# A change to a kernel

A Trainium2 kernel in raw Bass. Each change is traced through the code before it is run; then its result is given, and at the end why.

## The inputs

From the reference program:

~~~python
kernel_name = 'mk_prb_d1_jaxref_r4_3da668'
~~~

The reference program's inputs, by name, type and shape:

~~~text
L0_attn_x: float32 [4, 1024, 256]
L0_attn_gamma: float32 [256]
L0_attn_W_qkv: float32 [256, 3072]
L0_attn_W_gates: float32 [256, 16]
L0_attn_b_gates: float32 [16]
L0_attn_W_out: float32 [1024, 256]
L0_ffn_wqkv: float32 [2, 256, 1536]
L0_ffn_q_scale: float32 [2, 64]
L0_ffn_k_scale: float32 [2, 64]
L0_ffn_wo: float32 [2, 512, 256]
L0_ffn_ln_g: float32 [2, 256]
L0_ffn_ln_b: float32 [2, 256]
L0_ffn_w1: float32 [2, 256, 1364]
L0_ffn_b1: float32 [2, 1364]
L0_ffn_w2: float32 [2, 682, 256]
L0_ffn_b2: float32 [2, 256]
~~~

## The kernel

This version passes the check below. Parts that the changes do not touch are left out, as marked.

~~~python
from contextlib import ExitStack
import numpy as np
from concourse import mybir
F32 = mybir.dt.float32
F32R = mybir.dt.float32r
ALU = mybir.AluOpType
ACT = mybir.ActivationFunctionType
AXIS = mybir.AxisListType
P = 128
D = 256
CT = D // P
DH = 64
SEQ = 1024
BATCH = 4
TILES = 4
CHUNK = TILES * P
HALVES = SEQ // CHUNK
CHUNKS = BATCH * HALVES
PAIRS = 4
GROUP = 2 * PAIRS
GC = GROUP * DH
UNITS = 2 * PAIRS
HI, LO = 0, 1
PASSES = ((HI, HI), (HI, LO), (LO, HI))
MASKED = -1e30
VALUE, ZERO, VALUE_2 = range(3)
A_HEADS, A_WINDOW = 16, 64
A_GROUPS = A_HEADS // GROUP
A_INNER = A_HEADS * DH
def numbered(steps, sizes):
    first, n = {}, 0
    for step in steps:
        if step[0] in sizes:
# ... lines 34 to 36 left out
class Count:
    def __init__(self, sem, before, steps, sizes, unit=1, credit=0):
        self.sem, self.unit, self.credit = sem, unit, credit
        self.first0, self.before = numbered(before, sizes)
        self.first, self.each = numbered(steps, sizes)
    def number(self, it, step, i=0):
        return (self.first0 if it is None else self.first)[step] + i
    def past(self, it, step, i=0):
        return self.upto(it, self.number(it, step, i))
    def upto(self, it, n):
        if it is None:
            return self.credit + self.unit * (n + 1)
        return it * (self.unit * self.each) + (self.credit + self.unit * (self.before + n + 1))
def fill_steps(steps, sizes):
    return [(step, i) for step in steps if step[0] in sizes for i in range(sizes[step[0]])]
def key_tiles(half):
    for kt in range(-1 if half else 0, TILES):
# ... lines 54 to 73 stand in the diff
        minus_half = sb("minus_half", [P, TILES])
        x_tok = sb("x_tok", [P, TILES, D])
        xT = sb("xT", [P, 2, CT, CHUNK], F32R)
        q = sb("q", [P, A_GROUPS, PAIRS, CHUNK])
        o = sb("o", [P, A_GROUPS, 2, PAIRS, CHUNK], F32R)
        kT = sb("kT", [P, PAIRS, A_WINDOW + CHUNK])
# ... lines 80 to 87 stand in the diff
        mean_var = sb("mean_var", [P, TILES, 2])
        rstd = sb("rstd", [P, TILES])
        sumsq = sb("sumsq", [P, TILES])
# ... lines 91 to 144 stand in the diff
        hi_taken = count("hi_taken", highs)
        emptied = count("emptied", {kind: n for kind, n in fills.items() if kind not in wholes})
        copied = count("copied", wholes, credit=1)
        fills_before, fills_in = fill_steps(before, fills), fill_steps(steps, fills)
        def vacated(it, n):
            step, i = (fills_before if it is None else fills_in)[n]
            taken = copied if step[0] in wholes else emptied
            return taken.sem, taken.past(it, step, i)
# ... lines 153 to 159 stand in the diff
        o_emptied = count("o_emptied", {"values": 1}, credit=1)
        x_loaded = count("x_loaded", {"load_x": 1}, unit=16)
        bn_done = count("bn_done", {"norm_stats": 1})
        aggregated = count("aggregated", {"norm_stats": 1})
# ... lines 164 to 176 left out
        keys_back = count("keys_back", {"keys_back": 1}, unit=16, credit=1)
        y_loaded = count("y_loaded", {"load_y": 1}, unit=16)
        y_stored = count("y_stored", {"load_y": 1}, unit=16, credit=1)
        consts_loaded = nc.alloc_semaphore("a_consts_loaded")
        staged = [nc.alloc_semaphore(f"a_staged{i}") for i in range(3)]
        stage_hi_taken = nc.alloc_semaphore("a_stage_hi_taken")
        stage_emptied = nc.alloc_semaphore("a_stage_emptied")
        dve_carried, sp_carried, pool_carried = (nc.alloc_semaphore(f"a_{name}_carried") for name in ("dve", "sp", "pool"))
        zero_rows_ready = nc.alloc_semaphore("a_zero_rows_ready")
        zero_rows_stored = nc.alloc_semaphore("a_zero_rows_stored")
        exponent_ready = nc.alloc_semaphore("a_exponent_ready")
        zeroed = nc.alloc_semaphore("a_zeroed")
        CONSTS = 4
        pieces = []
        pieces.append((w_gates.rearrange("(c p) n -> p c n", p=P), wgate[:, HI], wgate[:, LO]))
# ... lines 192 to 201 left out
                return stages[i % 3][:, 0:shape[1]]
            return stages[i % 3][:, 0:shape[1] * shape[2]].rearrange("p (c n) -> p c n", n=shape[2])
        def prepared(it, h):
# ... lines 205 to 212 stand in the diff
            col = (2 * pair + head) * DH
            return values_of(half, group, tile)[:, col:col + DH]
        def like(source, place):
            if len(place.shape) == 2:
                return source[:]
            return source[:].rearrange("p (a b d) -> p a b d", a=place.shape[1], b=place.shape[2])
        block = ctx.enter_context(nc.Block())
# ... lines 220 to 226 stand in the diff
                sp.sem_inc(each.sem, 1)
            def load_x(it, h):
                if it is not None:
                    sp.wait_ge(filled.sem, filled.past(it, ("transpose_x", h - 1), CT - 1) if h else filled.upto(it, -1))
                sequence, half = prepared(it, h)
                sp.dma_start(x_tok[:], tokens_of(x, sequence, half)).then_inc(x_loaded.sem, 16)
            def store_normed(it, h):
                sp.wait_ge(x_normed.sem, x_normed.past(it, ("norm_apply", h)))
                sequence, half = prepared(it, h)
                sp.dma_start(tokens_of(normed, sequence, half, ahead=1), x_tok[:]).then_inc(normed_stored.sem, 16)
# ... lines 237 to 247 left out
            with sp.Fori(0, BATCH) as it:
                for step in steps:
# ... lines 250 to 254 left out
                    elif kind == "load_y":
                        sp.wait_ge(y_stored.sem, y_stored.upto(it, a - 1))
                        sp.sem_inc(sp_carried, 1)
                        sp.dma_start(y_tok[:], tokens_of(x, it, a)).then_inc(y_loaded.sem, 16)
                    elif kind == "keep_keys":
                        sp.wait_ge(copied.sem, copied.past(it, ("project_qk", a), 1) if a >= PAIRS else copied.upto(it, -1))
                        sp.sem_inc(sp_carried, 1)
                        sp.wait_ge(keys_kept.sem, keys_kept.upto(it, keys_kept.number(it, step) - 1))
# ... lines 263 to 274 stand in the diff
        @block.gpsimd
        def _(pool):
# ... lines 277 to 282 stand in the diff
            def rms_power(it, h):
                pool.wait_ge(ms_ready.sem, ms_ready.past(it, ("rms_scale", h)))
                nc.gpsimd.tensor_tensor(rms[:], rms[:], minus_half[:], ALU.pow).then_inc(rms_ready.sem, 1)
# ... lines 286 to 294 stand in the diff
                        power(it, a)
# ... lines 296 to 312 stand in the diff
        def _(pe):
            def take_bank(it, n):
                if n >= 3:
                    pe.wait_ge(*vacated(it, n - 3))
                elif it is not None:
                    pe.wait_ge(emptied.sem, emptied.upto(it, -1))
                    pe.wait_ge(copied.sem, copied.upto(it, -1))
                return bank[n % 3]
            def products(out, lhs, rhs, tiles):
                order = [(c, a, b) for c in range(tiles) for a, b in PASSES]
                for i, (c, a, b) in enumerate(order):
                    last = nc.tensor.matmul(out, lhs(c, a), rhs(c, b), start=(i == 0), stop=(i == len(order) - 1))
                return last
            def transpose_x(it, h):
                pe.wait_ge(x_ready.sem, x_ready.past(it, ("rms_apply", h)))
# ... lines 328 to 332 left out
            def gates(it, h):
# ... lines 334 to 339 left out
            def project_qk(it, a):
                k, pair = divmod(a, PAIRS)
                _, group = half_group(k)
                if k % A_GROUPS == 0 and pair == 0:
                    pe.wait_ge(emptied.sem, emptied.past(it, ("transpose_x", k // A_GROUPS - 1), CT - 1))
                for which in (0, 1):
                    out = take_bank(it, filled.number(it, ("project_qk", a), which))
                    col = which * A_INNER + (group * PAIRS + pair) * P
                    products(out[:], lambda c, part: wqkv[:, part, c, col:col + P], lambda c, part: xT[:, part, c, :],
                             CT).then_inc(filled.sem, 1)
            pe.wait_ge(consts_loaded, 16 * CONSTS)
            transpose_x(None, HALVES - 1)
            pe.wait_ge(stage_emptied, 5)
# ... lines 353 to 355 left out
            pe.wait_ge(stage_emptied, len(pieces))
            pe.wait_ge(zeroed, 1)
            with pe.Fori(0, BATCH) as it:
                for kind, a in steps:
# ... lines 360 to 413 stand in the diff
                        gates(it, a)
        def high_targets(it, kind, a):
            assert kind == "transpose_x"
            return [(lambda part, c=c: xT[:, part, c, :]) for c in range(CT)]
        def whole_targets(kind, a):
            if kind == "project_qk":
                k, pair = divmod(a, PAIRS)
# ... lines 421 to 430 stand in the diff
            act.sem_inc(copied.sem, 1)
            def take_high(it, kind, a):
                for i, place in enumerate(high_targets(it, kind, a)):
                    n = filled.number(it, (kind, a), i)
                    act.wait_ge(filled.sem, filled.upto(it, n))
                    nc.scalar.activation(place(HI), like(bank[n % 3], place(HI)), ACT.Copy).then_inc(hi_taken.sem, 1)
            def take_whole(it, kind, a):
                for i, place in enumerate(whole_targets(kind, a)):
# ... lines 439 to 444 stand in the diff
                    if it is not None or t:
                        act.wait_ge(squared.sem, squared.upto(it, squared.number(it, ("rms_sum", h), t) - 1))
                    nc.scalar.activation(square[:], x_tok[:, t, :], ACT.Square, accum_out=sumsq[:, t:t + 1]).then_inc(squared.sem, 1)
            def gates(it, h):
                act.wait_ge(gate_biased.sem, gate_biased.past(it, ("gates", h)))
                nc.scalar.activation(gate_in[:], gate_in[:], ACT.Exp, scale=-1.0).then_inc(gate_exped.sem, 1)
            for kind, a in before:
                if kind == "split":
                    act.wait_ge(staged[a % 3], 16 * (a // 3 + 1))
                    nc.scalar.activation(pieces[a][1], stage_of(a), ACT.Copy).then_inc(stage_hi_taken, 1)
# ... lines 455 to 462 left out
            with act.Fori(0, BATCH) as it:
                for kind, a in steps:
                    if kind == "project_qk" and PAIRS <= a < PAIRS * (A_GROUPS + 1):
# ... lines 466 to 478 stand in the diff
                    elif kind == "values":
                        _, group = half_group(a // PAIRS)
                        act.wait_ge(o_filled.sem, o_filled.past(it, (kind, a)))
                        nc.scalar.activation(o[:, group, HI, a % PAIRS, :], o_bank[:], ACT.Copy).then_inc(o_hi_taken.sem, 1)
# ... lines 483 to 487 left out
        def _(dve):
# ... lines 489 to 494 left out
            def norm_stats(it, h):
                dve.wait_ge(x_loaded.sem, x_loaded.past(it, ("load_x", h)))
# ... lines 497 to 499 left out
                dve.wait_ge(bn_done.sem, bn_done.past(it, ("norm_stats", h)))
# ... lines 501 to 504 left out
                dve.wait_ge(aggregated.sem, aggregated.past(it, ("norm_stats", h)))
                nc.vector.tensor_scalar(rstd[:], mean_var[:, :, 1], 1e-5, None, ALU.add).then_inc(var_ready.sem, 1)
            def norm_apply(it, h):
                dve.wait_ge(rstd_ready.sem, rstd_ready.past(it, ("norm_stats", h)))
# ... lines 509 to 512 left out
                dve.wait_ge(squared.sem, squared.past(it, ("rms_sum", h), TILES - 1))
                nc.vector.tensor_scalar(rms[:], sumsq[:], 1e-24, 1.0 / D, ALU.max, ALU.mult).then_inc(ms_ready.sem, 1)
            def rms_apply(it, h):
                dve.wait_ge(rms_ready.sem, rms_ready.past(it, ("rms_scale", h)))
                dve.wait_ge(normed_stored.sem, normed_stored.past(it, ("norm_apply", h)))
# ... lines 518 to 527 left out
                dve.wait_ge(gate_exped.sem, gate_exped.past(it, ("gates", h)))
                nc.vector.tensor_scalar(gate_in[:], gate_in[:], 1.0, None, ALU.add).then_inc(gate_plus_1.sem, 1)
                dve.wait_ge(gate_plus_1.sem, gate_plus_1.past(it, ("gates", h)))
# ... lines 531 to 533 left out
            for kind, a in before:
                if kind == "split":
                    _, hi, lo = pieces[a]
                    dve.wait_ge(stage_hi_taken, a + 1)
                    nc.vector.tensor_tensor(lo, stage_of(a), hi.bitcast(F32), ALU.subtract).then_inc(stage_emptied, 1)
                elif kind == "rms_apply":
                    dve.wait_ge(consts_loaded, 16 * CONSTS)
# ... lines 541 to 543 left out
                elif kind in highs:
                    take_low(None, kind, a)
# ... lines 546 to 580 stand in the diff
                        norm_apply(it, a)
                    elif kind == "rms_scale":
                        rms_scale(it, a)
# ... lines 584 to 587 left out
F_HEADS, F_WINDOW, F_DEPTH = 8, 128, 2
F_INNER = F_HEADS * DH
HID = D * 4 * 2 // 3
FH = 6
HT = -(-HID // FH)
# ... lines 593 to 599 left out
        def sb(name, shape, dt=F32):
            return ctx.enter_context(nc.sbuf_tensor(f"f{layer}_{name}", shape, dt))
        NU = HALVES * UNITS
        wqkv = sb("wqkv", [P, 2, CT, 3 * F_INNER], F32R)
# ... lines 604 to 611 left out
        ident = sb("ident", [P, P])
        mask = sb("mask", [P, 2, 2 * P])
# ... lines 614 to 620 left out
        kT = sb("kT", [P, PAIRS, P + CHUNK])
        v = sb("v", [P, TILES, F_INNER])
        v_kept = sb("v_kept", [P, F_INNER])
        probT = sb("probT", [P, 2, 2 * TILES * P])
        u = sb("u", [P, 4, 2, CHUNK], F32R)
        prob = sb("prob", [P, 2, 2, 2, 2 * P])
# ... lines 627 to 635 left out
        neg_max = sb("neg_max", [P, 2, 2, 2])
        row_sum = sb("row_sum", [P, 2, 2, 2])
        row_inv = sb("row_inv", [P, 2, 2, 2])
        halves = prob[:].rearrange("p a b c d -> p (a b c d)").rearrange("p (s n) -> p s n", s=2)
        stages = [halves[:, 0], halves[:, 1], x1[:].rearrange("p t d -> p (t d)")]
        scores = [[ctx.enter_context(nc.psum_tensor(f"f{layer}_scores{i}{h}", [P, 2, 2 * P], F32)) for h in (0, 1)] for i in (0, 1)]
        bank = [ctx.enter_context(nc.psum_tensor(f"f{layer}_bank{i}", [P, 512], F32)) for i in range(3)]
        o_bank = ctx.enter_context(nc.psum_tensor(f"f{layer}_o_bank", [P, CHUNK], F32))
        y_banks = scores[1]
        steps = []
# ... lines 646 to 674 left out
        before = [("load_x", e), ("load_tables", e), ("split", 0), ("transpose_x", e), ("split", 1), ("split", 2), ("split", 3),
                  ("scale_tables", e), ("project_qk", t0), ("project_qk", t0 + 1), ("rope", t0), ("split", 4), ("project_qk", t0 + 2),
                  ("rope_sum", t0), ("rope", t0 + 1), ("split", 5), ("project_qk", t0 + 3), ("rope_sum", t0 + 1), ("rope", t0 + 2),
                  ("split", 6), ("transpose_qk", t0), ("project_v", e), ("rope_sum", t0 + 2), ("rope", t0 + 3), ("split", 7),
                  ("transpose_qk", t0 + 1), ("rope_sum", t0 + 3), ("split", 8), ("transpose_qk", t0 + 2), ("split", 9),
                  ("transpose_qk", t0 + 3), ("split", 10), ("split", 11)]
        def sem(name):
            return nc.alloc_semaphore(f"f{layer}_{name}")
        def count(name, sizes, unit=1, credit=0):
            return Count(sem(name), before, steps, sizes, unit, credit)
        fills = {"project_qk": 2, "project_v": TILES, "project_o": TILES, "transpose": 2, "transpose_x": CT, "transpose_h": CT,
                 "transpose_qk": 2, "up": 2}
        wholes = {kind: fills[kind] for kind in ("project_v", "transpose", "transpose_qk")}
        highs = {kind: n for kind, n in fills.items() if kind not in ("project_qk", "project_o", "up", *wholes)}
        filled = count("filled", fills)
        hi_taken = count("hi_taken", highs)
        emptied = count("emptied", {kind: n for kind, n in fills.items() if kind not in wholes})
        copied = count("copied", wholes, credit=1)
# ... lines 693 to 697 left out
        scored = count("scored", {"scores": 1})
        negated = count("negated", {"scores": 2})
        exped = count("exped", {"scores": 2}, credit=1)
        inverted = count("inverted", {"weigh": 1})
# ... lines 702 to 704 left out
        o_emptied = count("o_emptied", {"values": 1}, credit=1)
# ... lines 706 to 736 left out
        consts_loaded = sem("consts_loaded")
        staged = [sem(f"staged{i}") for i in range(3)]
        stage_hi_taken = sem("stage_hi_taken")
        stage_emptied = sem("stage_emptied")
        dve_carried, sp_carried, pool_carried = sem("dve_carried"), sem("sp_carried"), sem("pool_carried")
        zeroed = sem("zeroed")
        pieces = []
# ... lines 744 to 762 left out
        def values_of(half, tile):
            return v_kept[:] if tile < 0 or (half == 0 and tile == TILES - 1) else v[:, tile]
        def value_operand(half, tile, pair, head):
            col = (2 * pair + head) * DH
            return values_of(half, tile)[:, col:col + DH]
# ... lines 768 to 845 left out
                        sp.wait_ge(scored.sem, scored.past(it, ("scores", (a + 1) * UNITS - 1)))
# ... lines 847 to 882 left out
                pool.wait_ge(clamped.sem, clamped.past(it, ("project_qk", a)))
# ... lines 884 to 931 left out
            def take_bank(it, n):
                if n >= 3:
                    pe.wait_ge(*vacated(it, n - 3))
                elif it is not None:
                    pe.wait_ge(emptied.sem, emptied.upto(it, -1))
                    pe.wait_ge(copied.sem, copied.upto(it, -1))
                return bank[n % 3]
            def products(out, lhs, rhs, tiles):
                order = [(c, a, b) for c in range(tiles) for a, b in PASSES]
                for i, (c, a, b) in enumerate(order):
                    last = nc.tensor.matmul(out, lhs(c, a), rhs(c, b), start=(i == 0), stop=(i == len(order) - 1))
                return last
# ... lines 944 to 951 left out
                    pe.wait_ge(x_loaded.sem, x_loaded.past(it, ("load_x", a)))
# ... lines 953 to 992 left out
                        pe.wait_ge(exped.sem, exped.past(it, ("scores", a - 2), 1) if a >= 2 else exped.upto(it, -1))
# ... lines 994 to 1003 left out
                            pe.wait_ge(normalized.sem, normalized.past(it, ("weigh", a), head))
# ... lines 1005 to 1020 left out
                        pe.wait_ge(o_emptied.sem, o_emptied.past(it, ("values", PAIRS * (a + 1) - 1)))
# ... lines 1022 to 1041 left out
                            pe.wait_ge(exped.sem, exped.past(it, ("scores", (a // FH + 1) * UNITS - 1), 1))
# ... lines 1043 to 1072 left out
                        act.wait_ge(emptied.sem, emptied.past(it, ("project_qk", a - 1), which))
# ... lines 1074 to 1098 left out
                            act.wait_ge(negated.sem, negated.past(it, ("scores", a), head))
# ... lines 1100 to 1129 left out
                    dve.wait_ge(raw_taken.sem, raw_taken.past(it, ("project_qk", a), which))
                    nc.vector.tensor_reduce(norm[:, a % TILES, which, :], square[:, which, :].rearrange("p (h d) -> p h d", d=DH), AXIS.X,
                                            ALU.add).then_inc(emptied.sem, 1)
                dve.wait_ge(emptied.sem, emptied.past(it, ("project_qk", a), KEY))
# ... lines 1134 to 1145 left out
                dve.wait_ge(norm_ready.sem, norm_ready.past(it, ("project_qk", a)))
# ... lines 1147 to 1180 left out
                        dve.wait_ge(exped.sem, exped.past(it, ("scores", a), 1))
# ... lines 1182 to 1244 left out
def local_attention_program(nc, x, gamma, w_qkv, w_gates, b_gates, w_out, wqkv, q_scale, k_scale, wo, ln_g, ln_b, w1, b1, w2, b2,
# ... lines 1246 to 1248 left out
    attended = nc.dram_tensor("attended", [BATCH, SEQ, D], F32).ap()
# ... lines 1250 to 1253 left out
def window_masks(window):
    query, key = np.arange(P)[:, None], np.arange(2 * P)[None]
    distance = P + query - key
# ... lines 1257 to 1262 stand in the diff
    inv_freq = f(1) / f(10000) ** (half_idx / f(DH))
    t = np.arange(SEQ, dtype=f)
    freqs = t[:, None] * inv_freq[None, :]
    base = (half_idx + f(0.4 * DH)) / f(1.4 * DH)
    scale = base[None, :] ** ((t - SEQ // 2) / f(F_WINDOW // 2))[:, None]
    freqs, scale = (np.concatenate([a, a], axis=-1) for a in (freqs, scale))
# ... lines 1269 to 1272 left out
def kernel(L0_attn_x, L0_attn_gamma, L0_attn_W_qkv, L0_attn_W_gates, L0_attn_b_gates, L0_attn_W_out, L0_ffn_wqkv, L0_ffn_q_scale,
           L0_ffn_k_scale, L0_ffn_wo, L0_ffn_ln_g, L0_ffn_ln_b, L0_ffn_w1, L0_ffn_b1, L0_ffn_w2, L0_ffn_b2):
    import concourse.bacc as bacc
    from concourse.bass_utils import run_bass_kernel_spmd
    arrays = {
# ... lines 1278 to 1284 stand in the diff
    args = [nc.dram_tensor(name, a.shape, mybir.dt.from_np(a.dtype), kind="ExternalInput").ap() for name, a in arrays.items()]
    out = nc.dram_tensor("out", (BATCH, SEQ, D), F32, kind="ExternalOutput").ap()
    local_attention_program(nc, *args, out)
    return run_bass_kernel_spmd(nc, [arrays], core_ids=[0]).results[0]["out"]
~~~

## The check

Each version is built for the chip and then run in the instruction-level simulator with its race detector on. The run must end, and the outputs must be finite and agree with the reference within bounds. A version can fail by a data race, a semaphore race, a deadlock, NaN or inf, wrong values, a read of memory that it has not written, or a refusal by the build. The simulator fills memory that was never written with NaN and refuses most reads of bytes that still belong to an earlier tile.

## Change 1, to the kernel above

~~~diff
--- before.py
+++ after.py
@@ -54,20 +54,42 @@
         yield kt, max(2 * kt + 1, 0) * P, min(2 * kt + 3, 2 * TILES) * P, max(kt, 0) * P, min(kt + 2, TILES) * P
 def tokens_of(state, sequence, half, ahead=0):
     return state[sequence, ahead + half * CHUNK:ahead + (half + 1) * CHUNK, :].rearrange("(t p) d -> p t d", p=P)
+A_ORDER = [("scores", 0), ("softmax", 0), ("weigh", 0), ("keep_keys", 0), ("scores", 1), ("transpose", 0), ("softmax", 1), ("weigh", 1),
+           ("keep_keys", 1), ("project_v", 0), ("project_v", 1), ("project_v", 2), ("project_v", 3), ("load_x", 0), ("scores", 2), ("values", 0),
+           ("transpose", 1), ("softmax", 2), ("weigh", 2), ("keep_keys", 2), ("norm_stats", 0), ("norm_apply", 0), ("scores", 3), ("load_y", 0),
+           ("project_qk", 4), ("values", 1), ("transpose", 2), ("softmax", 3), ("weigh", 3), ("keep_keys", 3), ("rms_sum", 0), ("rms_scale", 0),
+           ("scores", 4), ("project_qk", 5), ("values", 2), ("transpose", 3), ("softmax", 4), ("weigh", 4), ("keep_keys", 4), ("keys_back", 8),
+           ("rms_apply", 0), ("scores", 5), ("project_qk", 6), ("values", 3), ("transpose", 4), ("softmax", 5), ("weigh", 5), ("keep_keys", 5),
+           ("keys_back", 9), ("project_v", 4), ("project_v", 5), ("project_v", 6), ("project_v", 7), ("scores", 6), ("values", 4),
+           ("project_qk", 7), ("project_out", 0), ("project_out", 1), ("project_out", 2), ("project_out", 3), ("transpose", 5), ("softmax", 6),
+           ("weigh", 6), ("keep_keys", 6), ("keys_back", 10), ("transpose_x", 0), ("gates", 0), ("scores", 7), ("project_qk", 8), ("values", 5),
+           ("transpose", 6), ("softmax", 7), ("weigh", 7), ("keep_keys", 7), ("keys_back", 11), ("scores", 8), ("project_qk", 9), ("values", 6),
+           ("transpose", 7), ("softmax", 8), ("weigh", 8), ("keys_back", 12), ("scores", 9), ("project_qk", 10), ("values", 7), ("transpose", 8),
+           ("softmax", 9), ("weigh", 9), ("keys_back", 13), ("project_v", 8), ("project_v", 9), ("project_v", 10), ("project_v", 11),
+           ("load_x", 1), ("scores", 10), ("values", 8), ("project_qk", 11), ("project_out", 4), ("project_out", 5), ("project_out", 6),
+           ("project_out", 7), ("transpose", 9), ("softmax", 10), ("weigh", 10), ("keys_back", 14), ("norm_stats", 1), ("norm_apply", 1),
+           ("scores", 11), ("load_y", 1), ("project_qk", 12), ("values", 9), ("transpose", 10), ("softmax", 11), ("weigh", 11),
+           ("keys_back", 15), ("rms_sum", 1), ("rms_scale", 1), ("scores", 12), ("project_qk", 13), ("values", 10), ("transpose", 11),
+           ("softmax", 12), ("weigh", 12), ("rms_apply", 1), ("scores", 13), ("project_qk", 14), ("values", 11), ("transpose", 12),
+           ("softmax", 13), ("weigh", 13), ("project_v", 12), ("project_v", 13), ("project_v", 14), ("project_v", 15), ("scores", 14),
+           ("values", 12), ("project_qk", 15), ("project_out", 8), ("project_out", 9), ("project_out", 10), ("project_out", 11),
+           ("transpose", 13), ("softmax", 14), ("weigh", 14), ("transpose_x", 1), ("gates", 1), ("scores", 15), ("project_qk", 16),
+           ("values", 13), ("transpose", 14), ("softmax", 15), ("weigh", 15), ("project_qk", 17), ("values", 14), ("transpose", 15),
+           ("project_qk", 18), ("values", 15), ("project_qk", 19), ("project_out", 12), ("project_out", 13), ("project_out", 14),
+           ("project_out", 15)]
 def attention_phase(nc, x, gamma, w_qkv, w_gates, b_gates, w_out, masks, identity, normed, hidden, attended):
     with ExitStack() as ctx:
         def sb(name, shape, dt=F32):
             return ctx.enter_context(nc.sbuf_tensor("a_" + name, shape, dt))
         BLOCKS = HALVES * A_GROUPS
-        NU = BLOCKS * UNITS
-        NP = BLOCKS * PAIRS
-        K0 = P - A_WINDOW
-        KEYS = A_WINDOW + P
+        BLOCK = A_WINDOW
+        SLOT = 3 * BLOCK
+        PROBS = TILES * SLOT + BLOCK
         wqkv = sb("wqkv", [P, 2, CT, 3 * A_INNER], F32R)
         wout = sb("wout", [P, 2, A_INNER // P, D], F32R)
         wgate = sb("wgate", [P, 2, CT, A_HEADS], F32R)
         ident = sb("ident", [P, P])
-        mask = sb("mask", [P, 2, KEYS])
+        mask = sb("mask", [P, 2, P])
         gamma_row = sb("gamma_row", [P, D])
         bgate_row = sb("bgate_row", [P, A_HEADS])
         zero_rows = sb("zero_rows", [BATCH, D])
@@ -80,8 +102,8 @@
         k_kept = sb("k_kept", [P, A_GROUPS, PAIRS, A_WINDOW])
         v = sb("v", [P, TILES, GC])
         v_kept = sb("v_kept", [P, A_GROUPS, GC])
-        probT = sb("probT", [P, 2, 2 * TILES * P])
-        prob = sb("prob", [P, 2, 2, 2, 2 * P])
+        probT = sb("probT", [P, 2, 2, PROBS])
+        prob = sb("prob", [P, 2, 2, TILES, P])
         y_tok = sb("y_tok", [P, TILES, D])
         square = sb("square", [P, D], mybir.dt.bfloat16)
         bn = sb("bn", [P, TILES, 6])
@@ -91,54 +113,22 @@
         rms = sb("rms", [P, TILES])
         gate_in = sb("gate_in", [P, TILES, A_HEADS])
         gate = sb("gate", [P, HALVES, TILES, A_HEADS])
-        neg_max = sb("neg_max", [P, 2, 2, 2])
-        row_sum = sb("row_sum", [P, 2, 2, 2])
-        row_inv = sb("row_inv", [P, 2, 2, 2])
+        neg_max = sb("neg_max", [P, 2, 2, TILES])
+        row_sum = sb("row_sum", [P, 2, 2, TILES])
+        row_inv = sb("row_inv", [P, 2, 2, TILES])
         halves = prob[:].rearrange("p a b c d -> p (a b c d)").rearrange("p (s n) -> p s n", s=2)
         stages = [halves[:, 0], halves[:, 1], y_tok[:].rearrange("p t d -> p (t d)")]
-        scores = [[ctx.enter_context(nc.psum_tensor(f"a_scores{i}{h}", [P, 2, 2 * P], F32)) for h in (0, 1)] for i in (0, 1)]
+        scores = [[ctx.enter_context(nc.psum_tensor(f"a_scores{i}{h}", [P, TILES, P], F32)) for h in (0, 1)] for i in (0, 1)]
         bank = [ctx.enter_context(nc.psum_tensor(f"a_bank{i}", [P, 512], F32)) for i in range(3)]
         o_bank = ctx.enter_context(nc.psum_tensor("a_o_bank", [P, CHUNK], F32))
-        prepare = {2: "load_x", 4: "norm_stats", 5: "norm_apply", 6: "rms_sum", 7: "rms_scale", 9: "rms_apply",
-                   12: "transpose_x", 13: "gates"}
-        steps = []
-        for s in range(NU + 3):
-            k, r = divmod(s, UNITS)
-            if s < NU:
-                steps.append(("scores", s))
-            if s % (2 * UNITS) == 6 and s < NU:
-                steps.append(("load_y", s // (2 * UNITS)))
-            if r == 6:
-                steps.append(("project_qk", PAIRS * (k + 1)))
-            elif r in (0, 2) and k >= 1:
-                steps.append(("project_qk", PAIRS * k + 1 + r // 2))
-            if r == 4 and k >= 1:
-                steps.append(("project_out", k - 1))
-            if s >= 4 and s % 2 == 0:
-                steps.append(("values", (s - 4) // 2))
-            if r == 4 and k >= 1:
-                steps.append(("project_qk", PAIRS * k + 3))
-            if 2 <= s < NU + 2:
-                steps.append(("transpose", s - 2))
-            if s < NU:
-                steps += [("softmax", s), ("weigh", s)]
-            if r % 2 == 1 and k < A_GROUPS:
-                steps.append(("keep_keys", s // 2))
-            if r % 2 == 1 and A_GROUPS - 1 <= k < BLOCKS - 1:
-                steps.append(("keys_back", PAIRS * (k + 1) + r // 2))
-            if r == 2 and k < BLOCKS:
-                steps.append(("project_v", k))
-            for h in range(HALVES):
-                if s - 2 * UNITS * h in prepare:
-                    steps.append((prepare[s - 2 * UNITS * h], h))
-        steps += [("project_qk", PAIRS * BLOCKS + 3), ("project_out", BLOCKS - 1)]
+        steps = list(A_ORDER)
         e, a0 = HALVES - 1, PAIRS * BLOCKS
         before = [("load_x", e), ("norm_stats", e), ("norm_apply", e), ("rms_sum", e), ("rms_scale", e), ("split", 0), ("rms_apply", e),
                   ("split", 1), ("transpose_x", e), ("split", 2), ("split", 3), ("split", 4), ("gates", e), ("project_qk", a0), ("split", 5),
                   ("project_qk", a0 + 1), ("split", 6), ("project_qk", a0 + 2), ("split", 7), ("project_qk", a0 + 3), ("split", 8)]
         def count(name, sizes, unit=1, credit=0):
             return Count(nc.alloc_semaphore("a_" + name), before, steps, sizes, unit, credit)
-        fills = {"project_qk": 2, "project_v": TILES, "project_out": TILES, "transpose": 2, "transpose_x": CT, "gates": 1}
+        fills = {"project_qk": 2, "project_v": 1, "project_out": 1, "transpose": 2, "transpose_x": CT, "gates": 1}
         wholes = {kind: fills[kind] for kind in ("project_qk", "project_v", "transpose")}
         highs = {kind: n for kind, n in fills.items() if kind not in ("project_out", "gates", *wholes)}
         filled = count("filled", fills)
@@ -153,7 +143,7 @@
         scored = count("scored", {"scores": 1})
         negated = count("negated", {"scores": 2})
         exped = count("exped", {"scores": 2}, credit=1)
-        inverted = count("inverted", {"weigh": 1})
+        inverted = count("inverted", {"weigh": 2})
         normalized = count("normalized", {"weigh": 2})
         o_filled = count("o_filled", {"values": 1})
         o_hi_taken = count("o_hi_taken", {"values": 1})
@@ -205,8 +195,12 @@
             return 0 if it is None else (it + (h + 1) // HALVES) % BATCH, (h + 1) % HALVES
         def half_group(k):
             return (k // A_GROUPS) % HALVES, k % A_GROUPS
-        def unit_place(u):
-            return u // UNITS, u % UNITS // 2, 2 * (u % 2)
+        def blocks_of(row):
+            return row.rearrange("p (t s c) -> p t s c", t=TILES, c=BLOCK)
+        def lower_probs(head, turn):
+            return blocks_of(probT[0:BLOCK, turn, head, BLOCK:PROBS])[:, :, 0:2, :]
+        def upper_probs(head, turn):
+            return blocks_of(probT[BLOCK:P, turn, head, 0:PROBS - BLOCK])[:, :, 0:3:2, :]
         def values_of(half, group, tile):
             return v_kept[:, group] if tile < 0 or (half == 0 and tile == TILES - 1) else v[:, tile]
         def value_operand(half, group, tile, pair, head):
@@ -220,7 +214,7 @@
         @block.sync
         def _(sp):
             sp.dma_start(ident[:], identity).then_inc(consts_loaded, 16)
-            sp.dma_start(mask[:], masks.rearrange("s p k -> p s k")[:, :, K0:2 * P]).then_inc(consts_loaded, 16)
+            sp.dma_start(mask[:], masks.rearrange("s p k -> p s k")).then_inc(consts_loaded, 16)
             sp.dma_start(gamma_row[:], gamma.unsqueeze(0).broadcast_to([P, D])).then_inc(consts_loaded, 16)
             sp.dma_start(bgate_row[:], b_gates.unsqueeze(0).broadcast_to([P, A_HEADS])).then_inc(consts_loaded, 16)
             for each in (y_stored, keys_kept, keys_back):
@@ -263,12 +257,12 @@
                         sp.dma_start(k_kept[:, a // PAIRS, a % PAIRS, :], kT[:, a % PAIRS, CHUNK:CHUNK + A_WINDOW]).then_inc(keys_kept.sem, 16)
                     elif kind == "keys_back":
                         k, pair = divmod(a, PAIRS)
-                        sp.wait_ge(scored.sem, scored.past(it, ("scores", UNITS * (k - 1) + 2 * pair + 1)))
+                        sp.wait_ge(scored.sem, scored.past(it, ("scores", PAIRS * (k - 1) + pair)))
                         sp.wait_ge(keys_back.sem, keys_back.upto(it, keys_back.number(it, step) - 1))
                         sp.dma_start(kT[:, pair, 0:A_WINDOW], k_kept[:, k % A_GROUPS, pair, :]).then_inc(keys_back.sem, 16)
-                    elif kind == "project_out" and a % A_GROUPS == A_GROUPS - 1:
-                        sp.wait_ge(emptied.sem, emptied.past(it, step, TILES - 1))
-                        sp.dma_start(tokens_of(attended, it, a // A_GROUPS), y_tok[:]).then_inc(y_stored.sem, 16)
+                    elif kind == "project_out" and a // TILES % A_GROUPS == A_GROUPS - 1 and a % TILES == TILES - 1:
+                        sp.wait_ge(emptied.sem, emptied.past(it, step))
+                        sp.dma_start(tokens_of(attended, it, a // (A_GROUPS * TILES)), y_tok[:]).then_inc(y_stored.sem, 16)
             sp.wait_ge(y_stored.sem, y_stored.upto(BATCH, -1))
             sp.wait_ge(normed_stored.sem, normed_stored.upto(BATCH, -1))
             sp.wait_ge(zero_rows_stored, 16 * 2)
@@ -277,6 +271,8 @@
             pool.memset(zero_rows[:], 0.0).then_inc(zero_rows_ready, 1)
             pool.memset(minus_half[:], -0.5).then_inc(exponent_ready, 1)
             pool.memset(kT[:, :, 0:A_WINDOW], 0.0)
+            pool.memset(v_kept[:], 0.0)
+            pool.memset(probT[:], 0.0).then_inc(zeroed, 1)
             def power(it, h):
                 pool.wait_ge(var_ready.sem, var_ready.past(it, ("norm_stats", h)))
                 nc.gpsimd.tensor_tensor(rstd[:], rstd[:], minus_half[:], ALU.pow).then_inc(rstd_ready.sem, 1)
@@ -286,9 +282,6 @@
             pool.wait_ge(exponent_ready, 1)
             power(None, HALVES - 1)
             rms_power(None, HALVES - 1)
-            pool.wait_ge(stage_emptied, len(pieces))
-            pool.memset(prob[:, :, :, :, 0:K0], 0.0).then_inc(zeroed, 1)
-            pool.wait_ge(zeroed, 1)
             with pool.Fori(0, BATCH) as it:
                 for kind, a in steps:
                     if kind == "norm_stats":
@@ -296,17 +289,17 @@
                     elif kind == "rms_scale":
                         rms_power(it, a)
                     elif kind == "weigh":
-                        k, pair, tile = unit_place(a)
+                        k, pair = divmod(a, PAIRS)
                         half, group = half_group(k)
-                        if a % (2 * UNITS) == 0:
+                        if a % (A_GROUPS * PAIRS) == 0:
                             pool.wait_ge(gated.sem, gated.upto(it, half - 1))
-                        pool.wait_ge(inverted.sem, inverted.past(it, (kind, a)))
-                        pool.sem_inc(pool_carried, 1)
                         for head in (0, 1):
                             h = group * GROUP + 2 * pair + head
-                            for t in (0, 1):
-                                part = prob[:, a % 2, head, t, K0:2 * P]
-                                last = nc.gpsimd.tensor_scalar(part, part, row_inv[:, a % 2, head, t:t + 1], gate[:, half, tile + t, h:h + 1],
+                            pool.wait_ge(inverted.sem, inverted.past(it, (kind, a), head))
+                            pool.sem_inc(pool_carried, 1)
+                            for t in range(TILES):
+                                part = prob[:, a % 2, head, t, :]
+                                last = nc.gpsimd.tensor_scalar(part, part, row_inv[:, a % 2, head, t:t + 1], gate[:, half, t, h:h + 1],
                                                                ALU.mult, ALU.mult)
                             last.then_inc(normalized.sem, 1)
         @block.tensor
@@ -360,54 +353,58 @@
                     if kind == "project_qk":
                         project_qk(it, a)
                     elif kind == "scores":
-                        k, pair, tile = unit_place(a)
+                        k, pair = divmod(a, PAIRS)
                         half, group = half_group(k)
-                        if tile == 0:
-                            pe.wait_ge(copied.sem, copied.past(it, ("project_qk", PAIRS * k + pair), 1) if k else copied.upto(it, -1))
-                            if half:
-                                pe.wait_ge(keys_back.sem, keys_back.past(it, ("keys_back", PAIRS * k + pair)))
+                        pe.wait_ge(copied.sem, copied.past(it, ("project_qk", PAIRS * k + pair), 1) if k else copied.upto(it, -1))
+                        if half:
+                            pe.wait_ge(keys_back.sem, keys_back.past(it, ("keys_back", PAIRS * k + pair)))
                         pe.wait_ge(exped.sem, exped.past(it, ("scores", a - 2), 1) if a >= 2 else exped.upto(it, -1))
-                        for t in (0, 1):
-                            col = (tile + t) * P
-                            for head in (0, 1):
-                                rows = slice(DH * head, DH * (head + 1))
-                                mm = nc.tensor.matmul(scores[a % 2][head][:, t, K0:2 * P], q[rows, group, pair, col:col + P],
-                                                      kT[rows, pair, col:col + KEYS], start=True, stop=True)
+                        for t in range(TILES):
+                            for b in (0, 1):
+                                col = t * P + b * BLOCK
+                                for head in (0, 1):
+                                    rows = slice(DH * head, DH * (head + 1))
+                                    keys = kT[rows, pair, col:col + P].rearrange("p (s c) -> p s c", c=BLOCK)
+                                    out = scores[a % 2][head][b * BLOCK:(b + 1) * BLOCK, t, :].rearrange("p (s c) -> p s c", c=BLOCK)
+                                    mm = nc.tensor.matmul(out, q[rows, group, pair, col:col + BLOCK], keys if b else keys[:, ::-1, :],
+                                                          start=True, stop=True)
                         mm.then_inc(scored.sem, 1)
                     elif kind == "transpose":
                         for head in (0, 1):
                             out = take_bank(it, filled.number(it, (kind, a), head))
                             pe.wait_ge(normalized.sem, normalized.past(it, ("weigh", a), head))
-                            for j in range(4):
-                                last = nc.tensor.transpose(out[:, j * P:(j + 1) * P], prob[:, a % 2, head, j // 2, (j % 2) * P:(j % 2 + 1) * P],
-                                                           ident[:])
+                            for t in range(TILES):
+                                last = nc.tensor.transpose(out[:, t * P:(t + 1) * P], prob[:, a % 2, head, t, :], ident[:])
                             last.then_inc(filled.sem, 1)
                     elif kind == "values":
                         k, pair = divmod(a, PAIRS)
                         half, group = half_group(k)
-                        pe.wait_ge(copied.sem, copied.past(it, ("transpose", 2 * a + 1), 1))
+                        pe.wait_ge(copied.sem, copied.past(it, ("transpose", a), 1))
                         pe.wait_ge(o_emptied.sem, o_emptied.upto(it, a - 1))
-                        order = list(key_tiles(half))
-                        for i, (tile, p0, p1, o0, o1) in enumerate(order):
+                        order = [(t, BLOCK + t * SLOT, t * P, min(SLOT, CHUNK - t * P)) for t in range(TILES)]
+                        if half:
+                            order = [(-1, 0, 0, BLOCK)] + order
+                        for i, (tile, p0, o0, n) in enumerate(order):
                             for head in (0, 1):
-                                mm = nc.tensor.matmul(o_bank[DH * head:DH * (head + 1), o0:o1], value_operand(half, group, tile, pair, head),
-                                                      probT[:, head, p0:p1], start=(i == 0), stop=(i == len(order) - 1),
+                                mm = nc.tensor.matmul(o_bank[DH * head:DH * (head + 1), o0:o0 + n], value_operand(half, group, tile, pair, head),
+                                                      probT[:, a % 2, head, p0:p0 + n], start=(i == 0), stop=(i == len(order) - 1),
                                                       skip_group_check=True)
                         mm.then_inc(o_filled.sem, 1)
                     elif kind == "project_v":
-                        _, group = half_group(a)
-                        for t in range(TILES):
-                            out = take_bank(it, filled.number(it, (kind, a), t))
-                            col = 2 * A_INNER + group * GC
-                            products(out[:], lambda c, part: xT[:, part, c, t * P:(t + 1) * P], lambda c, part: wqkv[:, part, c, col:col + GC],
-                                     CT).then_inc(filled.sem, 1)
+                        k, t = divmod(a, TILES)
+                        _, group = half_group(k)
+                        out = take_bank(it, filled.number(it, (kind, a)))
+                        col = 2 * A_INNER + group * GC
+                        products(out[:], lambda c, part: xT[:, part, c, t * P:(t + 1) * P], lambda c, part: wqkv[:, part, c, col:col + GC],
+                                 CT).then_inc(filled.sem, 1)
                     elif kind == "project_out":
-                        _, group = half_group(a)
-                        pe.wait_ge(o_emptied.sem, o_emptied.past(it, ("values", PAIRS * (a + 1) - 1)))
-                        for t in range(TILES):
-                            out = take_bank(it, filled.number(it, (kind, a), t))
-                            products(out[:, 0:D], lambda c, part: o[:, group, part, c, t * P:(t + 1) * P],
-                                     lambda c, part: wout[:, part, group * PAIRS + c, :], PAIRS).then_inc(filled.sem, 1)
+                        k, t = divmod(a, TILES)
+                        _, group = half_group(k)
+                        if t == 0:
+                            pe.wait_ge(o_emptied.sem, o_emptied.past(it, ("values", PAIRS * (k + 1) - 1)))
+                        out = take_bank(it, filled.number(it, (kind, a)))
+                        products(out[:, 0:D], lambda c, part: o[:, group, part, c, t * P:(t + 1) * P],
+                                 lambda c, part: wout[:, part, group * PAIRS + c, :], PAIRS).then_inc(filled.sem, 1)
                     elif kind == "transpose_x":
                         transpose_x(it, a)
                     elif kind == "gates":
@@ -421,10 +418,8 @@
                 _, group = half_group(k)
                 return [q[:, group, pair, :], kT[:, pair, A_WINDOW:A_WINDOW + CHUNK]]
             if kind == "project_v":
-                half, group = half_group(a)
-                return [values_of(half, group, t) for t in range(TILES)]
-            assert kind == "transpose"
-            return [probT[:, head, a % 2 * 4 * P:(a % 2 + 1) * 4 * P] for head in (0, 1)]
+                k, t = divmod(a, TILES)
+                return [values_of(*half_group(k), t)]
         @block.scalar
         def _(act):
             act.sem_inc(exped.sem, 1)
@@ -439,6 +434,12 @@
                     n = filled.number(it, (kind, a), i)
                     act.wait_ge(filled.sem, filled.upto(it, n))
                     nc.scalar.activation(place, bank[n % 3][:], ACT.Copy).then_inc(copied.sem, 1)
+            def take_probs(it, a):
+                for head in (0, 1):
+                    n = filled.number(it, ("transpose", a), head)
+                    act.wait_ge(filled.sem, filled.upto(it, n))
+                    nc.scalar.activation(lower_probs(head, a % 2), blocks_of(bank[n % 3][0:BLOCK]), ACT.Copy)
+                    nc.scalar.activation(upper_probs(head, a % 2), blocks_of(bank[n % 3][BLOCK:P]), ACT.Copy).then_inc(copied.sem, 1)
             def rms_sum(it, h):
                 act.wait_ge(x_normed.sem, x_normed.past(it, ("norm_apply", h)))
                 for t in range(TILES):
@@ -466,13 +467,15 @@
                         act.wait_ge(keys_kept.sem, keys_kept.past(it, ("keep_keys", a - PAIRS)))
                     if kind in highs:
                         take_high(it, kind, a)
+                    elif kind == "transpose":
+                        take_probs(it, a)
                     elif kind in wholes:
                         take_whole(it, kind, a)
                     elif kind == "softmax":
                         for head in (0, 1):
                             act.wait_ge(negated.sem, negated.past(it, ("scores", a), head))
-                            for t in (0, 1):
-                                e = nc.scalar.activation(prob[:, a % 2, head, t, K0:2 * P], scores[a % 2][head][:, t, K0:2 * P], ACT.Exp,
+                            for t in range(TILES):
+                                e = nc.scalar.activation(prob[:, a % 2, head, t, :], scores[a % 2][head][:, t, :], ACT.Exp,
                                                          bias=neg_max[:, a % 2, head, t:t + 1], scale=-1.0,
                                                          accum_out=row_sum[:, a % 2, head, t:t + 1])
                             e.then_inc(exped.sem, 1)
@@ -546,35 +549,35 @@
             with dve.Fori(0, BATCH) as it:
                 for kind, a in steps:
                     if kind == "scores":
-                        k, _, tile = unit_place(a)
-                        half, _ = half_group(k)
+                        half, _ = half_group(a // PAIRS)
                         dve.wait_ge(scored.sem, scored.past(it, (kind, a)))
                         dve.sem_inc(dve_carried, 1)
                         for head in (0, 1):
-                            for t in (0, 1):
-                                s = scores[a % 2][head][:, t, K0:2 * P]
-                                m = nc.vector.tensor_tensor_reduce(out=s, in0=s, in1=mask[:, min(half * TILES + tile + t, 1)], scale=-DH ** -0.5,
+                            for t in range(TILES):
+                                s = scores[a % 2][head][:, t, :]
+                                m = nc.vector.tensor_tensor_reduce(out=s, in0=s, in1=mask[:, min(half * TILES + t, 1)], scale=-DH ** -0.5,
                                                                    scalar=3e38, op0=ALU.add, op1=ALU.min,
                                                                    accum_out=neg_max[:, a % 2, head, t:t + 1])
                             m.then_inc(negated.sem, 1)
                     elif kind in highs:
                         take_low(it, kind, a)
                     elif kind == "weigh":
-                        dve.wait_ge(exped.sem, exped.past(it, ("scores", a), 1))
-                        nc.vector.reciprocal(row_inv[:, a % 2], row_sum[:, a % 2]).then_inc(inverted.sem, 1)
+                        for head in (0, 1):
+                            dve.wait_ge(exped.sem, exped.past(it, ("scores", a), head))
+                            nc.vector.reciprocal(row_inv[:, a % 2, head], row_sum[:, a % 2, head]).then_inc(inverted.sem, 1)
                     elif kind == "values":
                         _, group = half_group(a // PAIRS)
                         dve.wait_ge(o_hi_taken.sem, o_hi_taken.past(it, (kind, a)))
                         nc.vector.tensor_tensor(o[:, group, LO, a % PAIRS, :], o_bank[:], o[:, group, HI, a % PAIRS, :].bitcast(F32),
                                                 ALU.subtract).then_inc(o_emptied.sem, 1)
                     elif kind == "project_out":
-                        half, group = half_group(a)
-                        if group == 0:
+                        k, t = divmod(a, TILES)
+                        half, group = half_group(k)
+                        if group == 0 and t == 0:
                             dve.wait_ge(y_loaded.sem, y_loaded.past(it, ("load_y", half)))
-                        for t in range(TILES):
-                            n = filled.number(it, (kind, a), t)
-                            dve.wait_ge(filled.sem, filled.upto(it, n))
-                            nc.vector.tensor_tensor(y_tok[:, t, :], bank[n % 3][:, 0:D], y_tok[:, t, :], ALU.add).then_inc(emptied.sem, 1)
+                        n = filled.number(it, (kind, a))
+                        dve.wait_ge(filled.sem, filled.upto(it, n))
+                        nc.vector.tensor_tensor(y_tok[:, t, :], bank[n % 3][:, 0:D], y_tok[:, t, :], ALU.add).then_inc(emptied.sem, 1)
                     elif kind == "norm_stats":
                         norm_stats(it, a)
                     elif kind == "norm_apply":
@@ -1257,6 +1260,13 @@
     other = np.where((distance >= 0) & (distance <= window), 0.0, MASKED)
     first = np.where(key < P, MASKED, other)
     return np.stack([first, other]).astype(np.float32)
+def block_masks():
+    query, key = np.arange(P)[:, None], np.arange(P)[None]
+    place = np.where(query < A_WINDOW, (key + A_WINDOW) % P, key)
+    distance = A_WINDOW + query % A_WINDOW - place
+    other = np.where((distance >= 0) & (distance <= A_WINDOW), 0.0, MASKED)
+    first = np.where((query < A_WINDOW) & (place < A_WINDOW), MASKED, other)
+    return np.stack([first, other]).astype(np.float32)
 def rotary_tables():
     f = np.float32
     half_idx = np.arange(0, DH, 2, dtype=f)
@@ -1278,7 +1288,7 @@
         "x": L0_attn_x, "gamma": L0_attn_gamma, "w_qkv": L0_attn_W_qkv, "w_gates": L0_attn_W_gates, "b_gates": L0_attn_b_gates,
         "w_out": L0_attn_W_out, "wqkv": L0_ffn_wqkv, "q_scale": L0_ffn_q_scale, "k_scale": L0_ffn_k_scale, "wo": L0_ffn_wo,
         "ln_g": L0_ffn_ln_g, "ln_b": L0_ffn_ln_b, "w1": L0_ffn_w1, "b1": L0_ffn_b1, "w2": L0_ffn_w2, "b2": L0_ffn_b2,
-        "gated_masks": window_masks(A_WINDOW), "layer_masks": window_masks(F_WINDOW), "identity": np.eye(P, dtype=np.float32),
+        "gated_masks": block_masks(), "layer_masks": window_masks(F_WINDOW), "identity": np.eye(P, dtype=np.float32),
         "tables": rotary_tables()}
     arrays = {f"in_{name}": np.ascontiguousarray(a) for name, a in arrays.items()}
     nc = bacc.Bacc("TRN2", target_bir_lowering=False, num_devices=1)
~~~

### Trace

1. The hunks, in order.
   - `A_ORDER` replaces the generated step list.
   - `mask`, `prob`, `probT` (832 columns per turn and head), the row statistics and `scores` are reshaped.
   - `fills` has `project_v` and `project_out` at 1 fill per step; `inverted` has 2 per `weigh`.
   - `lower_probs` and `upper_probs` are new.
   - SP: mask load, `keys_back`, and the `project_out` store are re-indexed.
   - Pool: `v_kept` and `probT` memsets with `zeroed`; `prob` memset removed; `weigh` is per head.
   - PE: `scores`, `transpose`, `values`, `project_v` and `project_out` are rewritten.
   - ACT: `take_probs` is new, softmax covers four tiles.
   - DVE: four-tile masking, reciprocal per head, single-tile `project_out`.
   - Host: `block_masks`.

2. Layout of `probT`. Slot `t` starts at 64+192t and holds query blocks 2t, 2t+1, 2t+2. `lower_probs` covers columns 64:832 as [64,4,3,64] and keeps s=0,1, which is key block 2t for queries 2t and 2t+1. `upper_probs` covers 0:768 and keeps s=0,2. For t=1 that is columns 192 and 320: slot 0's third block, and slot 1's second. Both sides of the copy are [64,4,2,64]. The unwritten blocks stay zero from the memset. Does ACT write before the memset ends? PE runs `pe.wait_ge(zeroed, 1)` before the loop and `take_probs` waits on `filled`; ordered.

3. Layout of `scores`. For b=0 the keys are blocks 2t-1 and 2t, reversed by `keys[:, ::-1, :]`; for b=1 they are 2t and 2t+1. Key columns 0 to 63 therefore hold block 2t in both halves, which is what `lower_probs` assumes. `block_masks` uses `place = (key+64)%128` for the first 64 queries, which matches. Each `scores` tensor is 4*128*4 = 2048 bytes, one bank. Heads, which are different row tiles, use different banks; the two b values use different quadrants. `start=True` clears bits only and nothing accumulates here, so the Trainium skill's PSUM page raises no objection.

4. `values` accumulation. Half 0 has outputs 0:192, 128:320, 256:448, 384:512. The first has `start=True` and clears the bank on its quadrants; later overlaps add and fresh columns overwrite, as the skill's PSUM page describes for trn2. Half 1 adds tile -1 at 0:64 first. Values are consistent if the operands are ready.

5. Key saving and restoring. `keys_back` 8 waits for `scores` 4, which precedes it in the list, and `keep_keys` 4 has waited for saves 0 to 3. `keys_back` 15 waits for `scores` 11, behind `project_qk` 11, whose ACT copy waits `keys_kept` for save 7. `project_qk` 4 follows `scores` 3 on PE, so overwriting `kT` pair 0 comes after `scores` 0. All ordered.

6. Removed Pool block: it held a wait on `stage_emptied` and the `prob` memset. Softmax now writes every `prob` column, and ACT reaches it through `negated`, after PE's own `pe.wait_ge(stage_emptied, len(pieces))`. `load_y` 0 overwrites `y_tok`, the stage of split 8. On SP it follows the store of `norm_apply` 0, which DVE produces after its split. Nothing is lost.

7. `project_v` against `values`, first trip. Who guarantees that `v` is written before PE reads it? The writer is ACT, `nc.scalar.activation(place, bank[n % 3][:], ACT.Copy).then_inc(copied.sem, 1)`, with places `v[:, 0]`, `v[:, 1]`, `v[:, 2]` and, for half 0, `v_kept[:, 0]`. The reader is `values` 0. Its only `copied` wait is `pe.wait_ge(copied.sem, copied.past(it, ("transpose", a), 1))`.
   The list reads `("transpose", 0), ("softmax", 1), ... ("project_v", 0) ... ("project_v", 3), ("load_x", 0), ("scores", 2), ("values", 0)`. `transpose` 0 comes before `project_v` 0 to 3, so the two `transpose` 0 copies are counts 0 and 1 within the trip and the four value copies are counts 2 to 5. The threshold covers counts 0 and 1 only.

8. Does another PE wait between supply the missing counts?
   - The bank number of `project_v` 3 is n=5; `take_bank` waits for n=2, the copy of `project_v` 0. That covers `v[:, 0]` only.
   - `scores` 2 waits `copied.upto(it, -1)`, the previous trip's end, and `exped` of `scores` 0, whose softmax on ACT precedes `project_v`.
   - `o_emptied.upto(it, -1)` concerns earlier outputs.
   - The next `take_bank` belongs to `transpose` 1, after `values` 0.

   So the copies into `v[:, 1]`, `v[:, 2]` and `v_kept[:, 0]` are ordered with nothing when `values` 0 reads them as the stationary operand. PE program order places the `project_v` matmuls first, but the copies run on ACT.

9. Is that one slip or the pattern? `values` 4: `transpose` 4 is listed before `project_v` 4 to 7, then `scores` 6, which waits `project_qk` 6, earlier still. Copies 5, 6 and 7 are unguarded. `values` 8 and `values` 12 come after `project_v` 8 to 11 and 12 to 15 with `transpose` 8 and 12 listed before them; the same gap. The old list put `project_v` at r=2 and waited on `("transpose", 2 * a + 1)`, issued at s=3, so its count passed the value copies.

10. Remaining places. `inverted` is waited per head and incremented per head. `project_out` waits `o_emptied` at t=0 of each block and DVE empties one tile per step; the store waits the last of four. `probT` turns: `transpose` 2 follows `values` 0 and 1 on PE, so reuse is safe.

11. Forecast. The fault present on every schedule is the unordered ACT write of `v` and `v_kept` against the PE read in `values` 0, repeated at `values` 4, 8 and 12. On the first trip `v[:, 1]` may also be still unwritten, but that depends on timing; the missing order does not. The race detector should report a data race first.

Verdict before the run: it fails with a data race (chance of passing: 5 in 100).

### Result

The version failed with a data race.

~~~text
RaceCondition: Single-core race (core 0)
READ(a_v) without proper synchronization with prior op WRITE(a_v) which is Activation instruction #46, but this READ is only synchronized with Activation instructions through #45.
Prior Instruction I-2393 : ACT Activation wait:S[a_filled]>=R[Activation_tmp_2390] out=[dt.float32@a_v_set+512:[[2048, 128], [1, 512]]] in=[dt.float32@a_bank0_set:[[512, 128], [1, 512]], 0, 1, 0] func=ActivationFunctionType.Copy  update:S[a_copied]++1
Current Instruction I-789 :  PE Matmult out=[dt.float32@a_o_bank_set+128:[[512, 64], [1, 192]]] in=[dt.float32@a_probT_set+256:[[3328, 128], [1, 192]], dt.float32@a_v_set+512:[[2048, 128], [1, 64]]] start_tensor_calc=False stop_tensor_calc=False tile_size=(128, 64) tile_position=(0, 0) 
~~~

## Trying a fix

Steps 7 to 9 found this fault. I-2393, Activation instruction #46, writes `a_v` at +512, which is `v[:, 1]`; I-789 reads it in `values` while synchronized only through #45. A repair must make `values` 0, 4, 8 and 12 wait for their block's last `project_v` copy.

~~~diff
--- before.py
+++ after.py
@@ -381,4 +381,6 @@
                         half, group = half_group(k)
                         pe.wait_ge(copied.sem, copied.past(it, ("transpose", a), 1))
+                        if pair == 0:
+                            pe.wait_ge(copied.sem, copied.past(it, ("project_v", TILES * (k + 1) - 1)))
                         pe.wait_ge(o_emptied.sem, o_emptied.upto(it, a - 1))
                         order = [(t, BLOCK + t * SLOT, t * P, min(SLOT, CHUNK - t * P)) for t in range(TILES)]
~~~

The new threshold names `project_v` 3, 7, 11 or 15, each listed before its `values` step, so ACT reaches the count without needing that step and no deadlock arises. Pairs 1 to 3 are covered by later `transpose` copies. Overwrites of `v` follow the previous block's last `values` on PE. No semaphore total or buffer changes. The remaining risk is a second fault in unprinted lines or in values that the race hid. Chance of passing: 88 in 100.

The patched version passed the check.

The run confirms, in the simulator, that the added wait cures the fault and that no second fault was hidden behind it; the patched version was not run on a chip. The wait stands once per block and gives up only the overlap of the block's last `project_v` copies with its first `values` step. Every line of the change stays, and no other printed place needs mending.

## Why change 1 failed

The rule comes from the code and the message: PE may read `v` or `v_kept` only after a wait that covers ACT's copy into it. Before the change, each block's `project_v` stood ahead of the `transpose` step that its first `values` awaited, at s=8k+2 against s=8k+3, so that one threshold also passed the value copies.

A run on a chip could go wrong: the Trainium skill's architecture page says engines synchronize only through semaphores, so stale or unwritten `v` can be read (not run).

The trace in hindsight. The forecast was right, and by the reported cause. Steps 7 and 8 decided it, and both hold: step 8's "That covers `v[:, 0]` only" leaves `v[:, 1]` as the first uncovered tile.

Step 9's repeats at `values` 4, 8 and 12 recount correctly. The failing run stopped before showing them, and the patched version waits at pair 0 of every block.

Step 6 rests partly on left-out SP dispatch lines for the `norm_apply` store. The pass settles, for the simulator only, the layout, `probT` reuse and key-saving questions of steps 2 to 5 and 10.

To carry over. When a step list is reordered, recount for each consumer which producers its existing semaphore threshold still covers, especially where a wait on one kind of step (`transpose`) had covered another (`project_v`) only by list position.
